# A change to a kernel

A Trainium2 kernel in Tile for eight cores. Each change is traced through the code before it is run; then its result is given, and at the end why.

## The inputs

From the reference program:

~~~python
kernel_name = 'mk_conv_seq_d2_conv_nchw256_492b0d'
~~~

The reference program's inputs, by name, type and shape, before any split over the cores:

~~~text
x: bfloat16 [16, 256, 32, 32]
L0_conv_w_qkv: bfloat16 [768, 256]
L0_conv_w_proj: bfloat16 [256, 256]
L0_conv_b_proj: bfloat16 [256]
L0_conv_g1: bfloat16 [256]
L0_conv_beta1: bfloat16 [256]
L0_conv_g2: bfloat16 [256]
L0_conv_beta2: bfloat16 [256]
L0_conv_w1: bfloat16 [1024, 256]
L0_conv_b1: bfloat16 [1024]
L0_conv_w2: bfloat16 [256, 1024]
L0_conv_b2: bfloat16 [256]
L1_conv_wf: bfloat16 [32, 256]
L1_conv_bf: bfloat16 [32]
L1_conv_wg: bfloat16 [32, 256]
L1_conv_bg: bfloat16 [32]
L1_conv_wh: bfloat16 [32, 256]
L1_conv_bh: bfloat16 [32]
L1_conv_wv: bfloat16 [256, 32]
L1_conv_bv: bfloat16 [256]
L1_conv_gamma: bfloat16 [1]
~~~

## The kernel

This version passes the check below. Parts that the changes do not touch are left out, as marked.

~~~python
from contextlib import contextmanager
from concourse import mybir
from concourse.libnrt import PhysicalAddress, get_dma_mask_from_physical, logical_to_physical_core_id
from concourse.masks import make_identity
F32 = mybir.dt.float32
F32R = mybir.dt.float32r
F16 = mybir.dt.float16
BF16 = mybir.dt.bfloat16
AF = mybir.ActivationFunctionType
OP = mybir.AluOpType
AX = mybir.AxisListType
SHIFT = 36.0
SCALE = 32.0 ** -0.5
def input_shard_spec():
    return {"x": (("core_a", "core_b", "hbm"), None, None, None)}
def kernel(tc, ins, outs):
    nc = tc.nc
    nc.scalar.preload_act_table_set("natural_log_exp_and_others")
    with (
        tc.manual_schedule(engines={mybir.EngineType.PE}),
        tc.sbuf_pool(name="const", bufs=1) as cp,
    ):
        k = Kernel(tc, nc, ins, outs, cp)
        with k.space("main"):
            k.build()
        with tc.If(k.unsafe != 0, preferred_fallthrough_block=False):
            k.recompute()
        with k.space("tail"):
            k.tail()
def drain(g):
    for _ in g:
        pass
class Feed:
    def __init__(self, *lanes):
        self.lanes = [list(l) for l in lanes]
    def step(self):
        for lane in self.lanes:
            while lane:
                try:
                    next(lane[0])
                    break
                except StopIteration:
                    lane.pop(0)
    def drain(self):
        while any(self.lanes):
            self.step()
class Kernel:
    def __init__(self, tc, nc, ins, outs, cp):
        self.tc, self.nc, self.ins, self.out = tc, nc, ins, outs[0]
        self.cp = cp
        self.spid = nc.sync.partition_id()
        self.q, self.k, self.rs = {}, {}, {}
        self.o = {}
        self.fa, self.ga, self.hs = {}, {}, {}
        self.flip, self.then = False, None
        self.units, self.wide, self.flags = [], False, set()
        self.slow = False
        self.groups = 0
        self.y2 = {(0, n): self.ct("y2%d" % n, [128, 2, 512], F32R) for n in range(2)}
        self.ob = [self.ct("ob0", [128, 2, 2, 512], BF16)]
        self.sums = self.ct("sums", [128, 16], F32)
        self.recs = self.ct("recs", [128, 16], F32)
        nc.gpsimd.memset(self.recs[:], 0.0)
    @contextmanager
    def space(self, name):
        with self.tc.sbuf_pool(name=name, bufs=1) as self.wp, self.tc.psum_pool(name=name + "p", bufs=1) as self.pp:
            yield
    def ct(self, name, shape, dt):
        return self.cp.tile(shape, dt, name=name)
    def wt(self, tag, shape, dt, bufs):
        return self.wp.tile(shape, dt, name=tag, tag=tag, bufs=bufs)
    def ps_s(self):
        return self.pp.tile([128, 1024], F32, name="s", tag="s", bufs=2)
    def ps_a(self):
        return self.pp.tile([128, 1024], F32, name="acc", tag="acc", bufs=1)
    def t4(self, shape, dt=F32R):
        return (self.wp if self.slow else self.cp).tile(shape, dt, name="t4", tag="t4", bufs=4)
    def pair(self):
        if self.wide:
            t = self.ps_s()
            return t[:, 0:512], t[:, 512:1024]
        return self.ps_f()[:], self.ps_f()[:]
    def pb(self):
        if self.wide:
            self.flip = not self.flip
            return self.ps_f()[:] if self.flip else self.ps_s()[:, 0:512]
        return self.ps_f()[:]
    def ps_f(self, dt=F32):
        return self.pp.tile([128, 512 if dt == F32 else 1024], dt, name="f", tag="f", bufs=2)
    def mm(self, out, l, r, start=True, stop=True):
        self.nc.tensor.matmul(out, l, r, start=start, stop=stop)
    def mm2(self, o0, o1, t0, t1, start=True, stop=True):
        for o, t in ((o0, t0), (o1, t1)):
            for j, (l, r) in enumerate(t):
                self.mm(o, l, r, j == 0 and start, j == len(t) - 1 and stop)
    def build(self):
        self.load()
        self.consts()
        drain(self.stats(0))
        self.wqkv([0, 2])
        drain(self.qk(0, 0))
        self.wqkv([4, 5])
        self.vscale(0)
        drain(self.vproj(0, 0))
        f0 = Feed([self.rest0(), self.stats(1), self.qk(1, 0), self.prep2(), self.qk(1, 1), self.rest1()])
        f1 = Feed(
            [self.vproj(1, 3), self.ffn(0, 0), self.sync("y2"), self.l1a(0)],
            [self.idle(8), self.ffn(0, 1), self.set("y2")],
        )
        f2 = Feed([self.gate(104), self.ffn(1, 0)])
        for pr in range(4):
            for qh in range(2):
                self.group(0, pr, qh)
        for qh in range(2):
            for pr in range(4):
                self.group(1, pr, qh)
        self.l1units(0)
        f = self.ffn(1, 1)
        f3 = Feed([self.gate(132), f])
        self.run({0: (f0,), 72: (f1, f2), 127: (f3, f3)}, {60: (f0,), 126: (f1, f2)})
        self.wide = True
        next(f)
        self.flush()
        for _ in range(2):
            next(f)
        self.check()
        drain(f)
    def check(self):
        nc = self.nc
        nc.vector.tensor_scalar(self.sums[64:128, :], self.sums[64:128, :], 2.0**61, None, op0=OP.is_lt)
        nc.vector.tensor_scalar(self.sums[0:64, :], self.recs[0:64, :], 2.0**61, None, op0=OP.is_lt)
        nc.vector.tensor_reduce(self.recs[:, 0:1], self.sums[:], axis=AX.X, op=OP.min)
        flag = self.ct("flag", [2, 2], mybir.dt.int32)
        p = self.ps_a()
        nc.tensor.matmul(p[0:2, 0:2], self.recs[:, 0:2], self.one1[:], start=True, stop=True)
        nc.vector.tensor_scalar(flag[0:1, :], p[0:1, 0:2], 127.5, None, op0=OP.is_lt)
        self.unsafe = nc.values_load(flag[0:1, 0:1], skip_runtime_bounds_check_because="only compared with zero")
    def tail(self):
        self.wide = True
        ev = [[self.wt("ev%d%d" % (i, n), [128, 8, 1024], BF16, 1) for n in range(2)] for i in range(2)]
        self.ob.append(self.wt("ob1", [128, 2, 2, 512], BF16, 1))
        groups = [list(range(8))]
        with self.tc.collective(replica_groups=groups, shared_outs=[e[:] for v in ev for e in v], sems=4) as cc:
            self.second(cc, ev)
    def second(self, cc, ev):
        f = self.l1b()
        next(f)
        self.send(cc, 0, (0, 1), ev[0])
        next(f)
        self.then = lambda n: self.send(cc, 1, (n,), ev[1])
        self.units, self.later = [], []
        self.l1units(1)
        s, p = {}, {}
        def front(n):
            s[n] = self.scores(self.units[n])
        def exp(n):
            p[n] = self.wt("p", [128, 1024], F32R, 5)
            self.nc.scalar.activation(p[n][:], s.pop(n)[:], AF.Exp)
        front(0)
        exp(0)
        for n in range(8):
            if n < 7:
                front(n + 1)
            if n < 2:
                next(f)
                next(f)
            if n:
                self.av(self.units[n - 1], p.pop(n - 1))
            if n == 2:
                drain(f)
            if n < 7:
                exp(n + 1)
            self.step_later()
        self.av(self.units[7], p.pop(7))
        self.flush()
    def recompute(self):
        wt = self.wt
        self.wide, self.slow = False, True
        for i in range(2):
            with self.tc.sbuf_pool(name="again%d" % i, bufs=1) as op:
                self.o[i, 0], self.o[i, 1] = (op.tile([128, 1024], F32R, name="os%d" % k) for k in range(2))
                with self.space("exact%d" % i):
                    drain(self.stats(i))
                    self.vscale(i)
                    for g in range(2):
                        drain(self.qk(i, g))
                        for pr in (2 * g, 2 * g + 1):
                            self.v[pr] = wt("v", [128, 8, 224], F32R, 1)
                            self.vfill(self.v[pr])
                            drain(self.vproj(i, pr))
                            for j in range(8):
                                self.exact(i, pr, j)
                with self.space("rest%d" % i):
                    drain(self.ffn(i, 0))
                    drain(self.ffn(i, 1))
                    if i == 0:
                        drain(self.l1a(0))
                        self.units = []
                        self.l1units(0)
                        self.run()
                        self.flush()
        self.slow = False
    def exact(self, i, pr, j):
        nc, wt = self.nc, self.wt
        c = slice(128 * j, 128 * j + 128)
        acc = self.ps_a()
        m = wt("m", [128, 2], F32, 1)
        for h in range(2):
            r = slice(64 * h, 64 * h + 64)
            s = self.ps_s()
            for n in range(2):
                ks = slice(512 * n, 512 * n + 512)
                self.mm(s[:, ks], self.q[i, pr][r, c], self.k[i, pr][r, ks])
            nc.vector.reduce_max(m[:, h : h + 1], s[:], axis=AX.X)
            nc.vector.tensor_scalar(m[:, h : h + 1], m[:, h : h + 1], -SCALE, None, op0=OP.mult)
            p = wt("pe", [128, 1024], F32, 1)
            nc.scalar.activation(p[:], s[:], AF.Exp, bias=m[:, h : h + 1], scale=SCALE)
            pt = wt("pt", [128, 8, 128], F32R, 1)
            for k0 in (0, 4):
                f = self.ps_f()
                for k in range(4):
                    nc.tensor.transpose(
                        f[:, 128 * k : 128 * k + 128], p[:, 128 * (k0 + k) : 128 * (k0 + k) + 128], self.id32[:]
                    )
                nc.vector.tensor_copy(pt[:, k0 : k0 + 4, :], f[:].rearrange("p (k c) -> p k c", k=4))
            for kt in range(8):
                self.mm(
                    acc[:, 0:128], self.v[pr][:, kt, 96 * h : 96 * h + 128], pt[:, kt, :],
                    h == 0 and kt == 0, h == 1 and kt == 7,
                )
        t = wt("at", [128, 128], F32, 1)
        nc.vector.tensor_copy(t[:], acc[:, 0:128])
        nc.scalar.activation(t[64:128, :], t[64:128, :], AF.Ln)
        rl = wt("rl", [64, 128], F32, 1)
        nc.scalar.activation(rl[:], t[64:128, :], AF.Exp, scale=-1.0)
        r0 = 64 * (pr % 2)
        nc.vector.tensor_tensor(self.o[i, pr // 2][r0 : r0 + 64, c], t[0:64, :], rl[:], op=OP.mult)
    def rest0(self):
        for pr in range(1, 4):
            yield from self.vproj(0, pr)
        self.wqkv([1, 3])
        yield
        yield from self.qk(0, 1)
    def idle(self, n):
        for _ in range(n):
            yield
    def set(self, f):
        self.flags.add(f)
        yield
    def sync(self, f):
        while f not in self.flags:
            yield
    def gate(self, n):
        while self.n < n:
            yield
    def rest1(self):
        self.vscale(1)
        for pr in range(3):
            yield from self.gate(16 * pr + 24)
            yield from self.vproj(1, pr)
    def load(self):
        nc, ins, ct, wt = self.nc, self.ins, self.ct, self.wt
        na = wt("y", [128, 2048], BF16, 2)
        nc_ = wt("y", [128, 2048], BF16, 2)
        nb = wt("hr", [128, 4096], BF16, 1)
        def part(t, a, b, c):
            return t[:, a : a + b * c].rearrange("p (b c) -> p b c", b=b)
# ... lines 268 to 292 left out
        nc.sync.dma_start(self.w2_n, ins["L0_conv_w2"][:, :].rearrange("(j p) c -> p j c", p=128))
        self.wfgh_n = wt("yb", [32, 3, 256], BF16, 2)
        for j, n in enumerate("fgh"):
            nc.sync.dma_start(self.wfgh_n[:, j, :], ins["L1_conv_w" + n][:, :])
        self.wv_n = ct("wv_n", [128, 2, 32], BF16)
        nc.sync.dma_start(self.wv_n[:], ins["L1_conv_wv"][:, :].rearrange("(j p) c -> p j c", p=128))
    def consts(self):
        nc, ct, ins = self.nc, self.ct, self.ins
        self.vinit()
        self.id32 = ct("id32", [128, 128], F32)
        make_identity(nc, self.id32[:])
        self.idh = ct("idh", [128, 128], F16)
        nc.vector.tensor_copy(self.idh[:], self.id32[:])
        onesf = ct("onesf", [128, 128], F32)
        nc.vector.memset(onesf[:], 1.0 / 256.0)
        self.ones_b = ct("ones_b", [128, 128], BF16)
        nc.vector.tensor_copy(self.ones_b[:], onesf[:])
        self.ones_r = ct("ones_r", [128, 128], F32R)
        nc.vector.tensor_copy(self.ones_r[:], onesf[:])
        self.one1 = ct("one1", [128, 2], F32)
        nc.vector.memset(self.one1[:], 1.0)
        self.vecs = ct("vecs", [128, 32], BF16)
        v = self.vecs
        nc.gpsimd.memset(v[:], 0.0)
        def col(c, n, k, p=128, p0=0):
            nc.gpsimd.dma_start(v[p0 : p0 + p, c : c + k], ins[n][:].rearrange("(j p) -> p j", p=p))
        col(0, "L0_conv_b_proj", 2)
        col(2, "L0_conv_b1", 8)
        col(10, "L0_conv_b2", 2)
        col(12, "L1_conv_bv", 2)
        for p0 in (0, 64):
            nc.gpsimd.memset(v[p0 + 32 : p0 + 64, 15:16], 1.0)
            col(14, "L1_conv_bf", 1, 32, p0)
            col(15, "L1_conv_bg", 1, 32, p0)
        col(16, "L1_conv_bh", 1, 32)
        nc.gpsimd.dma_start(v[:, 17:18], ins["L1_conv_gamma"][:].partition_broadcast(128))
        self.bqkv = ct("bqkv", [128, 6], F32)
        self.wqh = ct("wqh", [128, 2, 768], F16)
        self.wql = ct("wql", [128, 2, 768], F16)
        self.wmean = ct("wmean", [128, 6], F32)
    def wqkv(self, js):
        nc, wt = self.nc, self.wt
        for j in js:
            wg = wt("wg", [128, 256], F32, 2)
            m = self.wmean[:, j : j + 1]
            nc.vector.scalar_tensor_tensor(
                wg[:], self.wq_n[:, j, :], 1.0, self.g1b, op0=OP.mult, op1=OP.mult, accum_out=m
            )
            nc.vector.tensor_scalar(m, m, -1.0 / 256.0, None, op0=OP.mult)
            nc.vector.tensor_scalar(wg[:], wg[:], m, None, op0=OP.add)
            if j not in (2, 3):
                wb = wt("wb", [128, 256], F32, 1)
                nc.vector.scalar_tensor_tensor(
# ... lines 346 to 348 left out
            hl = wt("whl", [128, 2, 256], F16, 2)
            nc.vector.tensor_copy(hl[:, 0, :], wg[:])
            nc.vector.tensor_tensor(hl[:, 1, :], wg[:], hl[:, 0, :], op=OP.subtract)
            p = self.ps_f(F16)
            for e in range(2):
                for k in range(2):
                    c = 256 * e + 128 * k
                    nc.tensor.transpose(p[:, c : c + 128], hl[:, e, 128 * k : 128 * k + 128], self.idh[:])
            pv = p[:, 0:512].rearrange("p (e k c) -> p e k c", e=2, k=2)
            cs = slice(128 * j, 128 * j + 128)
            nc.scalar.copy(self.wqh[:, :, cs], pv[:, 0, :, :])
            nc.vector.tensor_copy(self.wql[:, :, cs], pv[:, 1, :, :])
    def prep2(self):
        nc, ct, wt = self.nc, self.ct, self.wt
        self.vf = ct("vf", [128, 32], F32)
        nc.vector.tensor_copy(self.vf[:], self.vecs[:])
        self.idb = ct("idb", [128, 128], BF16)
        nc.vector.tensor_copy(self.idb[:], self.id32[:])
        self.idr = ct("idr", [128, 128], F32R)
        nc.vector.tensor_copy(self.idr[:], self.id32[:])
        yield
        self.w1T = ct("w1T", [128, 2, 1024], F16)
# ... lines 371 to 406 left out
        self.wfg = ct("wfg", [128, 2, 2, 128], F32R)
        nc.gpsimd.memset(self.wfg[:].bitcast(F32), 0.0)
        self.wh = ct("wh", [128, 2, 32], BF16)
# ... lines 410 to 427 left out
        self.wvT = ct("wvT", [32, 256], F32R)
# ... lines 429 to 432 left out
        self.cb = ct("cb", [128, 2], F32)
# ... lines 434 to 471 left out
        nc, wt = self.nc, self.wt
# ... lines 473 to 485 left out
        nc, wt = self.nc, self.wt
# ... lines 487 to 497 left out
        def spread(dst, row, src, eng):
            for a in range(2):
                for h in range(2):
                    p0 = 64 * a + 32 * h
                    eng.dma_start(
                        dst[a][64 * h + row : 64 * h + row + 32, :].bitcast(F32), src[p0 : p0 + 32, :].bitcast(F32)
                    )
# ... lines 505 to 521 left out
    def vinit(self):
        nc = self.nc
        self.v = [self.wt("v%d" % p, [128, 8, 224], F32R, 1) for p in range(4)]
        for t in self.v:
            self.vfill(t)
    def vfill(self, t):
        nc = self.nc
        nc.gpsimd.memset(t[:].bitcast(F32), 0.0)
        nc.gpsimd.memset(t[:, :, 64:96].bitcast(F32), 1.0)
        nc.gpsimd.memset(t[:, :, 192:224].bitcast(F32), 1.0)
    def vscale(self, i):
        nc = self.nc
        rs = self.rs[i]
        pt = self.ps_f()
        for j in range(8):
            nc.tensor.matmul(
                pt[:, 2 * j : 2 * j + 2], rs[0:1, 128 * j : 128 * j + 128], self.one1[0:1, :], start=True, stop=True
            )
        self.rt = self.wt("rt", [128, 8, 2], F32, 1)
        nc.vector.tensor_copy(self.rt[:], pt[:, 0:16].rearrange("p (j c) -> p j c", j=8))
    def vproj(self, i, pr):
        nc = self.nc
        x = self.x[i]
        p = self.pair()
        for j in range(4):
            t = [
# ... lines 548 to 552 left out
            ]
            self.mm2(p[0][:, 64 * j : 64 * j + 64], p[1][:, 64 * j : 64 * j + 64], t[0], t[1])
        yield
        for n in range(2):
# ... lines 557 to 563 left out
    def proj_x(self, x, c0, n):
        p = self.pb()
        c = 0
        for w in (self.wqh, self.wql):
            for k in range(2):
                self.mm(p, w[:, k, c0 : c0 + 128], x[:, k, 512 * n : 512 * n + 512], c == 0, c == 3)
                c += 1
        return p
    def group(self, i, pr, qh):
        g = {"sub": (i, pr, qh)}
        self.units += [(g, kt) for kt in range(8)]
    def l1units(self, i):
        g = {"l1": i}
        self.units += [(g, u) for u in range(8)]
    def scores(self, u):
        g, kt = u
        t = self.ps_s()
        ks = slice(128 * kt, 128 * kt + 128)
        for h in range(2):
            if "l1" in g:
                fa, ga = self.fa[g["l1"]], self.ga[g["l1"]]
                r, n, j = slice(64 * h, 64 * h + 34), kt // 4, 2 * (kt % 4) + h
                l, r = ga[r, 128 * j : 128 * j + 128], fa[r, 512 * n : 512 * n + 512]
            else:
                i, pr, qh = g["sub"]
                l = self.k[i, pr][64 * h : 64 * h + 64, ks]
                r = self.q[i, pr][64 * h : 64 * h + 64, 512 * qh : 512 * qh + 512]
            self.mm(t[:, 512 * h : 512 * h + 512], l, r)
        return t
    def av(self, u, p):
        g, kt = u
        if kt == 0:
            g["acc"] = self.ps_a()
        if "l1" in g:
            n, hs = kt // 4, self.hs[g["l1"]]
            a = g["acc"][0:64, 512 * n : 512 * n + 512]
            for h in range(2):
                j = 2 * (kt % 4) + h
                self.mm(a, hs[:, j, :], p[:, 512 * h : 512 * h + 512], j == 0, j == 7)
            if kt % 4 == 3:
                self.later.append(self.l1c(g["l1"], n, a))
            return
        v = self.v[g["sub"][1]]
        for h in range(2):
            for r in range(2):
                self.mm(
                    g["acc"][:, 512 * r : 512 * r + 512], v[64 * r : 64 * r + 64, kt, 96 * h : 96 * h + 128],
                    p[64 * r : 64 * r + 64, 512 * h : 512 * h + 512], kt == 0 and h == 0, kt == 7 and h == 1,
                )
        if kt == 7:
            self.later.append(self.finish(g))
    def run(self, feeds={}, drains={}):
        nc, units = self.nc, self.units
        self.later = []
        s, p, feed = {0: self.scores(units[0])}, {}, ()
        done = 0
        for n, u in enumerate(units):
            self.n = n
            if n in drains:
                self.n = 999
                for f in drains[n]:
                    f.drain()
                self.n = n
            feed = feeds.get(n, feed)
            if n + 1 < len(units):
                s[n + 1] = self.scores(units[n + 1])
            for f in feed:
                f.step()
            due = 3 if n > 2 and units[n - 2][1] == 0 else 2
            while done <= n - due:
                self.av(units[done], p.pop(done))
                done += 1
            p[n] = self.wt("p", [128, 1024], F32R, 5)
            if "l1" in u[0]:
                nc.scalar.activation(p[n][:], s.pop(n)[:], AF.Exp)
            else:
                nc.scalar.activation(p[n][:], s.pop(n)[:], AF.Exp, bias=-SHIFT, scale=SCALE)
            self.step_later()
        for m in range(done, len(units)):
            self.av(units[m], p.pop(m))
            self.step_later()
    def step_later(self):
        for g in list(self.later):
            if next(g, 1):
                self.later.remove(g)
    def flush(self):
        for g in self.later:
            drain(g)
        self.later = []
    def finish(self, g):
        nc, wt = self.nc, self.wt
        acc = g["acc"]
        i, pr, qh = g["sub"]
        if (i, 0) not in self.o:
            for k in range(2):
                self.o[i, k] = wt("ot", [128, 1024], F32R, 2)
        t = wt("at", [128, 512], F32, 1)
        nc.vector.tensor_copy(t[:], acc[:, 0:512])
        gi = self.groups
        self.groups += 1
        nc.vector.scalar_tensor_tensor(
            t[:], acc[:, 512:1024], 1.0, t[:], op0=OP.mult, op1=OP.add, accum_out=self.sums[:, gi : gi + 1]
        )
        nc.vector.tensor_scalar(t[64:128, :], t[64:128, :], 2.0**-62, 2.0**62, op0=OP.max, op1=OP.min)
        if (i, pr, qh) != (1, 3, 1):
            yield
            yield
        rl = wt("rl", [128, 512], F32, 1)
        nc.scalar.activation(rl[64:128, :], t[64:128, :], AF.Ln)
        nc.scalar.activation(
            rl[0:64, :], rl[64:128, :], AF.Exp, scale=-1.0, accum_out=self.recs[0:64, gi : gi + 1]
        )
        r0 = 64 * (pr % 2)
        nc.vector.tensor_tensor(
            self.o[i, pr // 2][r0 : r0 + 64, 512 * qh : 512 * qh + 512], t[0:64, :], rl[0:64, :], op=OP.mult
        )
    def ffn(self, i, n):
        nc, wt = self.nc, self.wt
        x = self.x[i]
        last = (i, n) == (1, 1) and not self.slow
        c = slice(512 * n, 512 * n + 512)
        y = wt("y", [128, 2, 512], F32, 2)
        yr = wt("yb", [128, 2, 512], BF16, 2)
        sq = wt("sqh", [128, 2, 512], F32R, 2)
        for m in range(2):
            p = self.ps_f()
            for k in range(2):
                self.mm(p[:], self.wpT[:, k, 128 * m : 128 * m + 128], self.o[i, k][:, c], k == 0, k == 1)
            yield
            nc.vector.scalar_tensor_tensor(
                y[:, m, :], p[:], self.bproj[:, m : m + 1], x[:, m, c], op0=OP.add, op1=OP.add
            )
            (nc.vector if last else nc.gpsimd).tensor_copy(yr[:, m, :], y[:, m, :])
            nc.scalar.activation(sq[:, m, :], y[:, m, :], AF.Square)
        yield
        rs = wt("lnt", [128, 512], F32, 2)
        yield from self.rstd(yr, sq, rs[:], rs)
        yh = wt("yb", [128, 2, 512], F16, 2)
        for m in range(2):
            nc.vector.tensor_tensor(yh[:, m, :], y[:, m, :], rs[:], op=OP.mult)
        yield
        if n == 1 and i == 0 and not self.slow:
            h = [wt("kp", [128, 4, 512], F16, 5), wt("qp", [128, 4, 512], F16, 5)]
            hr = [h[f // 4][:, f % 4, :] for f in range(8)]
        else:
            h = wt("hr", [128, 8, 512], F16, 1)
            hr = [h[:, f, :] for f in range(8)]
        if last:
            yield from self.ffn_wide(i, n, y, yh, hr)
            return
        for f in range(8):
            p = self.pb()
            for k in range(2):
                self.mm(p, self.w1T[:, k, 128 * f : 128 * f + 128], yh[:, k, :], k == 0, k == 1)
            yield
            if f % 2:
                nc.scalar.activation(hr[f], p, AF.Relu, bias=self.b1[:, f : f + 1])
            else:
                nc.vector.tensor_scalar(hr[f], p, self.b1[:, f : f + 1], 0.0, op0=OP.add, op1=OP.max)
        if (i, n) not in self.y2:
            self.y2[i, n] = self.t4([128, 2, 512])
        y2 = self.y2[i, n]
        for m in range(2):
            p = self.pb()
            for f in range(8):
                self.mm(p, self.w2T[:, f, 128 * m : 128 * m + 128], hr[f], f == 0, f == 7)
                if f == 3:
                    yield
            yield
            nc.vector.scalar_tensor_tensor(
                y2[:, m, :], p, self.vf[:, 10 + m : 11 + m], y[:, m, :], op0=OP.add, op1=OP.add
            )
    def ffn_wide(self, i, n, y, yh, hr):
        nc = self.nc
        y2 = self.y2[i, n] = self.t4([128, 2, 512])
        o = self.ps_f(), self.ps_f()
        def second(f):
            for m in range(2):
                self.mm(o[m][:], self.w2T[:, f, 128 * m : 128 * m + 128], hr[f], f == 0, f == 7)
        for f in range(0, 8, 2):
            s = self.ps_s()
            for e in range(2):
                for k in range(2):
                    self.mm(
                        s[:, 512 * e : 512 * e + 512], self.w1T[:, k, 128 * (f + e) : 128 * (f + e) + 128], yh[:, k, :],
                        k == 0, k == 1,
                    )
            nc.vector.tensor_scalar(hr[f], s[:, 0:512], self.b1[:, f : f + 1], 0.0, op0=OP.add, op1=OP.max)
            nc.scalar.activation(hr[f + 1], s[:, 512:1024], AF.Relu, bias=self.b1[:, f + 1 : f + 2])
            yield
            if f:
                second(f - 2)
                second(f - 1)
        second(6)
        second(7)
        for m in range(2):
            nc.vector.scalar_tensor_tensor(
                y2[:, m, :], o[m][:], self.vf[:, 10 + m : 11 + m], y[:, m, :], op0=OP.add, op1=OP.add
            )
    def l1a(self, i):
        nc, wt = self.nc, self.wt
        y2b = wt("hr", [128, 2, 1024], BF16, 1)
        if i not in self.fa:
            self.fa[i], self.ga[i] = self.t4([128, 1024]), self.t4([128, 1024])
            self.hs[i] = self.cp.tile([128, 8, 64], F32R, name="hs%d" % i)
        fa, ga, hs = self.fa[i], self.ga[i], self.hs[i]
        for j, d in ((0, fa), (1, ga)):
            p = self.pair()
            self.fg(i, j, p)
            yield
            for n in range(2):
                b = self.vf[:, 14 + j : 15 + j]
                nc.vector.tensor_scalar(d[:, 512 * n : 512 * n + 512], p[n], b, None, op0=OP.add)
        nc.gpsimd.memset(hs[:, :, 32:64].bitcast(F32), 1.0)
        yield
        for n in range(2):
            nc.gpsimd.tensor_copy(y2b[:, :, 512 * n : 512 * n + 512], self.y2[i, n][:].bitcast(F32))
        mx = wt("mx", [128, 8, 2], F32, 1)
        for j in range(8):
            p = self.pair()
            self.by_query(fa, ga, j, p)
            yield
            for h in range(2):
                nc.vector.reduce_max(mx[:, j, h : h + 1], p[h], axis=AX.X)
        p = self.pair()
        self.hproj(y2b, p)
        yield
        for n in range(2):
            nc.vector.tensor_copy(hs[:, 4 * n : 4 * n + 4, 0:32], p[n][:, 0:128].rearrange("p (j c) -> p j c", j=4))
        nc.vector.tensor_tensor(mx[:, :, 0], mx[:, :, 0], mx[:, :, 1], op=OP.max)
        mhl = wt("mhl", [128, 8, 2], F32R, 1)
        for n in range(2):
            yield from self.maxrow(fa, mx[:, 4 * n : 4 * n + 4, 0], mhl[:, 4 * n : 4 * n + 4, :], n)
    def fg(self, i, j, p):
        t = [[(self.wfg[:, k, j, :], self.y2[i, n][:, k, :]) for k in range(2)] for n in range(2)]
        self.mm2(p[0], p[1], t[0], t[1])
    def by_query(self, fa, ga, j, p):
        for h in range(2):
            r = slice(64 * h, 64 * h + 32)
            self.mm(p[h], fa[r, 128 * j : 128 * j + 128], ga[r, 512 * h : 512 * h + 512])
    def hproj(self, y2b, p):
        for j in range(4):
            t = [[(y2b[:, k, 512 * n + 128 * j : 512 * n + 128 * j + 128], self.wh[:, k, :]) for k in range(2)] for n in range(2)]
            self.mm2(p[0][:, 32 * j : 32 * j + 32], p[1][:, 32 * j : 32 * j + 32], t[0], t[1])
    def maxrow(self, fa, mx, mhl, n):
        nc = self.nc
        nc.vector.tensor_scalar(mhl[:, :, 0], mx, -1.0, None, op0=OP.mult)
        nc.vector.scalar_tensor_tensor(
            mhl[:, :, 1], mx, -1.0, mhl[:, :, 0].bitcast(F32), op0=OP.mult, op1=OP.subtract
        )
        yield
        p = self.ps_f()
        for j in range(4):
            self.mm(p[0:2, 128 * j : 128 * j + 128], mhl[:, j, :], self.idr[:])
        yield
        c = slice(512 * n, 512 * n + 512)
        nc.vector.tensor_copy(fa[32:34, c], p[0:2, :])
        nc.scalar.copy(fa[96:98, c], p[0:2, :])
    def l1b(self):
        nc, wt = self.nc, self.wt
        y2b = wt("hr", [128, 2, 1024], BF16, 1)
        fa, ga = self.fa[1], self.ga[1] = wt("fa", [128, 1024], F32R, 1), wt("ga", [128, 1024], F32R, 1)
        hs = self.hs[1] = wt("hs1", [128, 8, 64], F32R, 1)
        nc.gpsimd.memset(hs[:, :, 32:64].bitcast(F32), 1.0)
        for j, d in ((0, fa), (1, ga)):
            p = self.pair()
            self.fg(1, j, p)
            b = self.vf[:, 14 + j : 15 + j]
            nc.vector.tensor_scalar(d[:, 0:512], p[0], b, None, op0=OP.add)
            nc.scalar.activation(d[:, 512:1024], p[1], AF.Identity, bias=b)
        for n in range(2):
            nc.scalar.copy(y2b[:, :, 512 * n : 512 * n + 512], self.y2[1, n][:].bitcast(F32))
        yield
        mx = wt("mx", [128, 8, 2], F32, 1)
        mhl = wt("mhl", [128, 8, 2], F32R, 1)
        for j in range(4):
            p = self.ps_s()
            self.by_query(fa, ga, j, (p[:, 0:512], p[:, 512:1024]))
            nc.vector.reduce_max(mx[:, j, 0:1], p[:], axis=AX.X)
        p = self.ps_f()[:], self.ps_f()[:]
        self.hproj(y2b, p)
        for n in range(2):
            nc.scalar.copy(hs[:, 4 * n : 4 * n + 4, 0:32], p[n][:, 0:128].rearrange("p (j c) -> p j c", j=4))
        drain(self.maxrow(fa, mx[:, 0:4, 0], mhl[:, 0:4, :], 0))
        yield
        for j in range(4, 8):
            p = self.ps_f()[:], self.ps_f()[:]
            self.by_query(fa, ga, j, p)
            for h in range(2):
                nc.vector.reduce_max(mx[:, j, h : h + 1], p[h], axis=AX.X)
            yield
        nc.vector.tensor_tensor(mx[:, 4:8, 0], mx[:, 4:8, 0], mx[:, 4:8, 1], op=OP.max)
        drain(self.maxrow(fa, mx[:, 4:8, 0], mhl[:, 4:8, :], 1))
    def l1c(self, i, n, acc):
        nc, wt = self.nc, self.wt
        c = slice(512 * n, 512 * n + 512)
        rl = wt("rl", [128, 512], F32, 1)
        xn = wt("at", [128, 512], F32R, 1)
        nc.scalar.activation(rl[32:64, :], acc[32:64, :], AF.Ln)
        nc.scalar.activation(rl[0:32, :], rl[32:64, :], AF.Exp, scale=-1.0)
        nc.vector.tensor_tensor(xn[0:32, :], acc[0:32, :], rl[0:32, :], op=OP.mult)
        p = self.ps_f(), self.ps_f()
        for m in range(2):
            self.mm(p[m][:], self.idr[:], self.y2[i, n][:, m, :], True, False)
        yield
        yield
        for m in range(2):
            self.mm(p[m][:], self.wvT[:, 128 * m : 128 * m + 128], xn[0:32, :], False, True)
        nc.vector.tensor_scalar(self.ob[i][:, n, 0, :], p[0][:], self.cb[:, 0:1], None, op0=OP.add)
        nc.scalar.activation(self.ob[i][:, n, 1, :], p[1][:], AF.Identity, bias=self.cb[:, 1:2])
        if self.then:
            self.then(n)
    def send(self, cc, i, ns, ev):
        nc, tc, ob = self.nc, self.tc, self.ob[i]
        for arm in tc.SwitchCoreId([mybir.EngineType.Pool], n=128):
            r = arm.logical % 8
            root = PhysicalAddress.from_phys(
                logical_to_physical_core_id(arm.logical - r, arm.node_id_4), node_id=arm.node_id_4
            )
            mask = get_dma_mask_from_physical(arm.pa.phys, root.phys)
            if not r:
                cc.wait_entry_barrier(synchronizes=[])
            for n in ns:
                if r:
                    cc.remote_dma(
                        ev[n][:, r, :], ob[:, n, :, :].rearrange("p m c -> p (m c)"), remote_sem=cc.sems[2 * i + n],
                        pid=root.pnc, routing_id=root.rid, dma_engine_mask=mask,
                    )
                else:
                    cc.wait_inc(cc.sems[2 * i + n], self.arrivals(arm), acquire=[ev[n][:]])
        with tc.If(self.spid == 0):
            for n in ns:
                for r in range(8):
                    t = ev[n][:, r, :] if r else ob[:, n, :, :].rearrange("p m c -> p (m c)")
                    nc.sync.dma_start(
                        self.out[2 * r + i, :, 16 * n : 16 * n + 16, :].rearrange("(m p) a b -> p m (a b)", p=128),
                        t.rearrange("p (m c) -> p m c", m=2),
                    )
    @staticmethod
    def arrivals(arm):
        return sum(
            bin(
                get_dma_mask_from_physical(logical_to_physical_core_id(arm.logical + r, arm.node_id_4), arm.pa.phys)
            ).count("1")
            for r in range(1, 8)
        )
~~~

## The check

Each version is built for the chip and then run in the instruction-level simulator with its race detector on. The run must end, and the outputs must be finite and agree with the reference within bounds. A version can fail by a data race, a semaphore race, a deadlock, NaN or inf, wrong values, a read of memory that it has not written, or a refusal by the build. The simulator fills memory that was never written with NaN and refuses most reads of bytes that still belong to an earlier tile. Tile gives a tile its slot at its first write; tiles of one tag take their slots in the order in which the code first writes them, while other ready work may be reordered; a deadlock over slots is found when the kernel is built. The race detector takes semaphore waits and drains, with what follows from them, as order. Queue order serves between TensorE's matmuls and transposes, except in the row-tile case below; on another engine it does not order a compute instruction's write after an earlier compute instruction's read, whatever the distance. It also counts as data races, when nothing orders them, two engines on one PSUM bank and 32-partition quadrant, reads included; two matmuls from different row tiles of one tiling mode into one bank and quadrant; and two Pool instructions in which different Q7 cores both read or both write the same 16 partitions, the cores being counted from each operand's start partition. A wait on an engine's compute instruction covers its earlier compute instructions. Most reads of SBUF or PSUM bytes last written under another tensor's name are refused, padding included.

## Change 1, to the kernel above

~~~diff
--- before.py
+++ after.py
@@ -30,6 +30,10 @@
 def drain(g):
     for _ in g:
         pass
+def take(g, n):
+    for _ in range(n):
+        next(g)
+        yield
 class Feed:
     def __init__(self, *lanes):
         self.lanes = [list(l) for l in lanes]
@@ -116,15 +120,25 @@
                 self.group(1, pr, qh)
         self.l1units(0)
         f = self.ffn(1, 1)
-        f3 = Feed([self.gate(132), f])
+        f3 = Feed([self.gate(133), take(f, 3), self.idle(1), take(f, 1)])
         self.run({0: (f0,), 72: (f1, f2), 127: (f3, f3)}, {60: (f0,), 126: (f1, f2)})
         self.wide = True
+        g = self.l1pre()
+        next(f)
+        self.finish_run(1)
+        next(g)
+        next(f)
         next(f)
         self.flush()
-        for _ in range(2):
-            next(f)
+        next(g)
+        next(f)
+        next(g)
+        next(f)
+        next(g)
+        next(f)
         self.check()
         drain(f)
+        drain(g)
     def check(self):
         nc = self.nc
         nc.vector.tensor_scalar(self.sums[64:128, :], self.sums[64:128, :], 2.0**61, None, op0=OP.is_lt)
@@ -144,12 +158,13 @@
             self.second(cc, ev)
     def second(self, cc, ev):
         f = self.l1b()
+        self.units, self.later = [], []
+        self.l1units(1)
+        self.units[0][0]["acc"] = self.ps_a()
         next(f)
         self.send(cc, 0, (0, 1), ev[0])
         next(f)
         self.then = lambda n: self.send(cc, 1, (n,), ev[1])
-        self.units, self.later = [], []
-        self.l1units(1)
         s, p = {}, {}
         def front(n):
             s[n] = self.scores(self.units[n])
@@ -198,7 +213,10 @@
                         self.units = []
                         self.l1units(0)
                         self.run()
+                        self.finish_run()
                         self.flush()
+                    else:
+                        drain(self.l1pre())
         self.slow = False
     def exact(self, i, pr, j):
         nc, wt = self.nc, self.wt
@@ -303,12 +321,12 @@
         make_identity(nc, self.id32[:])
         self.idh = ct("idh", [128, 128], F16)
         nc.vector.tensor_copy(self.idh[:], self.id32[:])
-        onesf = ct("onesf", [128, 128], F32)
-        nc.vector.memset(onesf[:], 1.0 / 256.0)
+        onesf = self.wt("wg", [128, 256], F32, 2)[:, 0:128]
+        nc.vector.memset(onesf, 1.0 / 256.0)
         self.ones_b = ct("ones_b", [128, 128], BF16)
-        nc.vector.tensor_copy(self.ones_b[:], onesf[:])
+        nc.vector.tensor_copy(self.ones_b[:], onesf)
         self.ones_r = ct("ones_r", [128, 128], F32R)
-        nc.vector.tensor_copy(self.ones_r[:], onesf[:])
+        nc.vector.tensor_copy(self.ones_r[:], onesf)
         self.one1 = ct("one1", [128, 2], F32)
         nc.vector.memset(self.one1[:], 1.0)
         self.vecs = ct("vecs", [128, 32], BF16)
@@ -592,7 +610,7 @@
         return t
     def av(self, u, p):
         g, kt = u
-        if kt == 0:
+        if kt == 0 and "acc" not in g:
             g["acc"] = self.ps_a()
         if "l1" in g:
             n, hs = kt // 4, self.hs[g["l1"]]
@@ -601,7 +619,7 @@
                 j = 2 * (kt % 4) + h
                 self.mm(a, hs[:, j, :], p[:, 512 * h : 512 * h + 512], j == 0, j == 7)
             if kt % 4 == 3:
-                self.later.append(self.l1c(g["l1"], n, a))
+                (self.later if g["l1"] else self.held).append(self.l1c(g["l1"], n, a))
             return
         v = self.v[g["sub"][1]]
         for h in range(2):
@@ -614,7 +632,7 @@
             self.later.append(self.finish(g))
     def run(self, feeds={}, drains={}):
         nc, units = self.nc, self.units
-        self.later = []
+        self.later, self.held = [], []
         s, p, feed = {0: self.scores(units[0])}, {}, ()
         done = 0
         for n, u in enumerate(units):
@@ -639,8 +657,13 @@
             else:
                 nc.scalar.activation(p[n][:], s.pop(n)[:], AF.Exp, bias=-SHIFT, scale=SCALE)
             self.step_later()
-        for m in range(done, len(units)):
-            self.av(units[m], p.pop(m))
+        self.left = [(units[m], p.pop(m)) for m in range(done, len(units))]
+    def finish_run(self, later=0):
+        for u in self.left:
+            self.av(*u)
+        self.left = []
+        self.later, self.held = self.held, []
+        for _ in range(later):
             self.step_later()
     def step_later(self):
         for g in list(self.later):
@@ -681,6 +704,8 @@
         nc, wt = self.nc, self.wt
         x = self.x[i]
         last = (i, n) == (1, 1) and not self.slow
+        if last:
+            self.y2[i, n] = self.t4([128, 2, 512])
         c = slice(512 * n, 512 * n + 512)
         y = wt("y", [128, 2, 512], F32, 2)
         yr = wt("yb", [128, 2, 512], BF16, 2)
@@ -735,7 +760,7 @@
             )
     def ffn_wide(self, i, n, y, yh, hr):
         nc = self.nc
-        y2 = self.y2[i, n] = self.t4([128, 2, 512])
+        y2 = self.y2[i, n]
         o = self.ps_f(), self.ps_f()
         def second(f):
             for m in range(2):
@@ -786,7 +811,8 @@
             for h in range(2):
                 nc.vector.reduce_max(mx[:, j, h : h + 1], p[h], axis=AX.X)
         p = self.pair()
-        self.hproj(y2b, p)
+        for n in range(2):
+            self.hproj(y2b[:, :, 512 * n : 512 * n + 512], p[n])
         yield
         for n in range(2):
             nc.vector.tensor_copy(hs[:, 4 * n : 4 * n + 4, 0:32], p[n][:, 0:128].rearrange("p (j c) -> p j c", j=4))
@@ -803,8 +829,8 @@
             self.mm(p[h], fa[r, 128 * j : 128 * j + 128], ga[r, 512 * h : 512 * h + 512])
     def hproj(self, y2b, p):
         for j in range(4):
-            t = [[(y2b[:, k, 512 * n + 128 * j : 512 * n + 128 * j + 128], self.wh[:, k, :]) for k in range(2)] for n in range(2)]
-            self.mm2(p[0][:, 32 * j : 32 * j + 32], p[1][:, 32 * j : 32 * j + 32], t[0], t[1])
+            for k in range(2):
+                self.mm(p[:, 32 * j : 32 * j + 32], y2b[:, k, 128 * j : 128 * j + 128], self.wh[:, k, :], k == 0, k == 1)
     def maxrow(self, fa, mx, mhl, n):
         nc = self.nc
         nc.vector.tensor_scalar(mhl[:, :, 0], mx, -1.0, None, op0=OP.mult)
@@ -819,31 +845,65 @@
         c = slice(512 * n, 512 * n + 512)
         nc.vector.tensor_copy(fa[32:34, c], p[0:2, :])
         nc.scalar.copy(fa[96:98, c], p[0:2, :])
+    def l1pre(self):
+        nc, wt = self.nc, self.wt
+        if 1 not in self.fa:
+            self.fa[1], self.ga[1] = self.t4([128, 1024]), self.t4([128, 1024])
+            self.hs[1] = self.ct("hs1", [128, 8, 64], F32R)
+            self.mx = self.ct("mx1", [128, 8, 2], F32)
+        fa, ga, hs = self.fa[1], self.ga[1], self.hs[1]
+        y = self.y2[1, 0]
+        y2b = wt("yb", [128, 2, 512], BF16, 2)
+        nc.gpsimd.memset(hs[:, :, 32:64].bitcast(F32), 1.0)
+        nc.gpsimd.tensor_copy(y2b[:], y[:].bitcast(F32))
+        p = self.ps_f()[:], self.ps_f()[:]
+        for j in range(2):
+            for k in range(2):
+                self.mm(p[j], self.wfg[:, k, j, :], y[:, k, :], k == 0, k == 1)
+        yield
+        nc.vector.tensor_scalar(fa[:, 0:512], p[0], self.vf[:, 14:15], None, op0=OP.add)
+        nc.scalar.activation(ga[:, 0:512], p[1], AF.Identity, bias=self.vf[:, 15:16])
+        self.maxes(0, 0, self.ps_a())
+        yield
+        self.maxes(2, 0, self.ps_a())
+        yield
+        p = self.ps_a()
+        self.hproj(y2b, p)
+        yield
+        nc.scalar.copy(hs[:, 0:4, 0:32], p[:, 0:128].rearrange("p (j c) -> p j c", j=4))
+    def maxes(self, j0, h, p):
+        for a in range(2):
+            r = slice(64 * a, 64 * a + 32)
+            c = 128 * (j0 + a)
+            self.mm(p[:, 512 * a : 512 * a + 512], self.fa[1][r, c : c + 128], self.ga[1][r, 512 * h : 512 * h + 512])
+        self.nc.vector.tensor_reduce(
+            self.mx[:, j0 : j0 + 2, h : h + 1], p[:].rearrange("p (a c) -> p a c", a=2), axis=AX.X, op=OP.max
+        )
+    def warm(self, n):
+        for _ in range(n):
+            self.mm(self.units[0][0]["acc"][64:128, 512:1024], self.ones_b[:, 0:64], self.x[0][:, 0, 0:512])
     def l1b(self):
         nc, wt = self.nc, self.wt
-        y2b = wt("hr", [128, 2, 1024], BF16, 1)
-        fa, ga = self.fa[1], self.ga[1] = wt("fa", [128, 1024], F32R, 1), wt("ga", [128, 1024], F32R, 1)
-        hs = self.hs[1] = wt("hs1", [128, 8, 64], F32R, 1)
-        nc.gpsimd.memset(hs[:, :, 32:64].bitcast(F32), 1.0)
-        for j, d in ((0, fa), (1, ga)):
-            p = self.pair()
-            self.fg(1, j, p)
-            b = self.vf[:, 14 + j : 15 + j]
-            nc.vector.tensor_scalar(d[:, 0:512], p[0], b, None, op0=OP.add)
-            nc.scalar.activation(d[:, 512:1024], p[1], AF.Identity, bias=b)
-        for n in range(2):
-            nc.scalar.copy(y2b[:, :, 512 * n : 512 * n + 512], self.y2[1, n][:].bitcast(F32))
-        yield
-        mx = wt("mx", [128, 8, 2], F32, 1)
+        y2b = wt("y2b", [128, 2, 512], BF16, 1)
+        fa, ga, hs, mx = self.fa[1], self.ga[1], self.hs[1], self.mx
+        y = self.y2[1, 1]
+        p = self.pair()
+        for j in range(2):
+            for k in range(2):
+                self.mm(p[j], self.wfg[:, k, j, :], y[:, k, :], k == 0, k == 1)
+        nc.scalar.activation(ga[:, 512:1024], p[1], AF.Identity, bias=self.vf[:, 15:16])
+        nc.vector.tensor_scalar(fa[:, 512:1024], p[0], self.vf[:, 14:15], None, op0=OP.add)
+        nc.scalar.copy(y2b[:], y[:].bitcast(F32))
+        self.warm(3)
+        yield
         mhl = wt("mhl", [128, 8, 2], F32R, 1)
-        for j in range(4):
-            p = self.ps_s()
-            self.by_query(fa, ga, j, (p[:, 0:512], p[:, 512:1024]))
-            nc.vector.reduce_max(mx[:, j, 0:1], p[:], axis=AX.X)
-        p = self.ps_f()[:], self.ps_f()[:]
+        for j in (0, 2):
+            self.maxes(j, 1, self.ps_s())
+        p = self.ps_f()
         self.hproj(y2b, p)
-        for n in range(2):
-            nc.scalar.copy(hs[:, 4 * n : 4 * n + 4, 0:32], p[n][:, 0:128].rearrange("p (j c) -> p j c", j=4))
+        nc.scalar.copy(hs[:, 4:8, 0:32], p[:, 0:128].rearrange("p (j c) -> p j c", j=4))
+        self.warm(3)
+        nc.vector.tensor_tensor(mx[:, 0:4, 0], mx[:, 0:4, 0], mx[:, 0:4, 1], op=OP.max)
         drain(self.maxrow(fa, mx[:, 0:4, 0], mhl[:, 0:4, :], 0))
         yield
         for j in range(4, 8):
@@ -851,6 +911,7 @@
             self.by_query(fa, ga, j, p)
             for h in range(2):
                 nc.vector.reduce_max(mx[:, j, h : h + 1], p[h], axis=AX.X)
+            self.warm(2)
             yield
         nc.vector.tensor_tensor(mx[:, 4:8, 0], mx[:, 4:8, 0], mx[:, 4:8, 1], op=OP.max)
         drain(self.maxrow(fa, mx[:, 4:8, 0], mhl[:, 4:8, :], 1))
@@ -862,15 +923,19 @@
         nc.scalar.activation(rl[32:64, :], acc[32:64, :], AF.Ln)
         nc.scalar.activation(rl[0:32, :], rl[32:64, :], AF.Exp, scale=-1.0)
         nc.vector.tensor_tensor(xn[0:32, :], acc[0:32, :], rl[0:32, :], op=OP.mult)
-        p = self.ps_f(), self.ps_f()
+        if i:
+            p = self.ps_f()[:], self.ps_f()[:]
+        else:
+            t = self.ps_s()
+            p = t[:, 0:512], t[:, 512:1024]
         for m in range(2):
-            self.mm(p[m][:], self.idr[:], self.y2[i, n][:, m, :], True, False)
+            self.mm(p[m], self.idr[:], self.y2[i, n][:, m, :], True, False)
         yield
         yield
         for m in range(2):
-            self.mm(p[m][:], self.wvT[:, 128 * m : 128 * m + 128], xn[0:32, :], False, True)
-        nc.vector.tensor_scalar(self.ob[i][:, n, 0, :], p[0][:], self.cb[:, 0:1], None, op0=OP.add)
-        nc.scalar.activation(self.ob[i][:, n, 1, :], p[1][:], AF.Identity, bias=self.cb[:, 1:2])
+            self.mm(p[m], self.wvT[:, 128 * m : 128 * m + 128], xn[0:32, :], False, True)
+        nc.vector.tensor_scalar(self.ob[i][:, n, 0, :], p[0], self.cb[:, 0:1], None, op0=OP.add)
+        nc.scalar.activation(self.ob[i][:, n, 1, :], p[1], AF.Identity, bias=self.cb[:, 1:2])
         if self.then:
             self.then(n)
     def send(self, cc, i, ns, ev):
~~~

### Trace

1. The diff, in order.
- `take(g, n)`: a new generator that forwards n steps.
- `build`: f3 gates at 133, then three steps, one idle, one step. After `run` come `l1pre`, `finish_run(1)`, interleaved `next(f)`/`next(g)`, then `check` and both drains.
- `second`: units are built earlier, and the accumulator (PSUM tag "acc") is taken before `l1b`.
- `recompute`: `finish_run()` for i = 0, `drain(self.l1pre())` for i = 1.
- `consts`: `onesf` becomes columns 0:128 of a "wg" tile.
- `av`, `run`, `finish_run`: l1 generators of sample 0 go to `held`, leftover units to `left`.
- `ffn`/`ffn_wide`: `y2[1,1]` is made at the start of `ffn`.
- `l1a`, `hproj`: one half per call.
- `l1pre`: `fa[1]`, `ga[1]` from tag "t4", `hs1` and `mx1` from the const pool; "yb", "f" and "acc" tiles.
- `maxes`, `warm`, `l1b`: new scratch matmuls, the second half in the tail, the old "fa"/"ga" tags gone.
- `l1c`: sample 0 uses an "s" tile, sample 1 two "f" tiles.

2. f3. There are 16 x 8 + 8 = 136 units, n from 0 to 135. `(f3, f3)` steps twice per n. At 133 the gate ends and f steps 1 and 2 run; at 134 step 3, then the idle; at 135 step 4. After `run`, f makes step 5 before `finish_run`, steps 6 and 7 before `flush`, steps 8 to 10 before `check`. `ffn(1, 1)` has three yields, then those of `rstd` (left out), one more, then four in `ffn_wide`.

3. `finish_run(1)` moves two l1c generators to `later` and steps both, so both "s" slots are held until `flush` issues the `wvT` matmuls. Would a third "s" write come before `flush`? It would if `ffn_wide` began by step 7, that is, if `rstd` yielded fewer than three times. `rstd` is left out, so nothing is claimed here.

4. `onesf`. `nc.vector.memset(onesf, 1.0 / 256.0)` writes exactly the 128 columns that the two copies read. Later "wg" tiles are written over all 256 columns by `scalar_tensor_tensor` before they are read. No unwritten byte is read.

5. `hproj`. With `y2b[:, :, 512 * n : ...]`, j = 3 reads columns 384:512 of the half, the same bytes as 512n + 384 before. Output columns 96:128 go to `p[n]`. In `l1pre`, `p` is the whole acc tile and `p[:, 0:128]` lies in its first bank. Shapes agree.

6. `maxes`. `p[:, 512 * a : ...]` gives each row tile (rows 0:32 and 64:96) its own bank, 512 fp32 = 2 KiB. The two row tiles therefore do not share a bank. `reduce` writes `[128, 2, 1]` into `mx`. For j0 = 0 and 2 with h = 0, then h = 1 in the tail, columns 0 and 1 of rows 0 to 3 are all written before the `max`. For j = 4 to 7 both columns are written in `l1b`.

7. `warm` writes partitions 64:128 of the accumulator's second bank; `av` writes partitions 0:64. Both are TensorE, the quadrants differ, and `l1c` reads partitions 0:64 only. The operands `ones_b` and `self.x[0]` are old tiles. The dtype of `x` against bf16 `ones_b` rests on `load`; `x` meets F16 weights in `proj_x`, so 2-byte types meet here.

8. Tag "t4". `t4` is untouched: `tile(shape, dtype, name="t4", tag="t4", bufs=4)`, each 4 KiB per partition. Who uses it? Before, in the printed lines: `fa[0]` and `ga[0]` in `l1a(0)`, `y2[1,0]` in `ffn(1, 0)`, `y2[1,1]`. `y2[0,n]` come from `ct` in `__init__`. That is four tiles of the printed lines in four slots. Now `l1pre` asks `self.fa[1], self.ga[1] = self.t4(...), self.t4(...)` in the main space, with `slow` False, so from `cp`: six such tiles in four slots.

9. Order of first writes. `fa[0]`, `ga[0]` and `y2[1,0]` are written during `run`, through f1 and f2, both drained at 126. Then `fa[1]` is first written by `nc.vector.tensor_scalar(fa[:, 0:512], ...)` in the second `next(g)`, and `ga[1]` by the activation after it. `y2[1,1]` is written only at the end of `ffn_wide`, although its `tile()` call is earlier. The first three hold three slots, `fa[1]` takes the fourth, and `ga[1]` is the fifth.

10. Can one of the first three be released by then? In main, `fa[0]` and `ga[0]` are last read by `scores` of the eight l1 units, all issued inside `run`. That alone would free two slots in time.

11. But are there later accessors? `recompute` for i = 0 runs `drain(self.l1a(0))`. There `if i not in self.fa` is false, as `self.fa[0]` was set in main, so `fa, ga, hs = self.fa[i], self.ga[i], self.hs[i]` names the same tiles and writes them by `tensor_scalar(d[...])`. `l1units(0)` and `self.run()` then read them. Both are traced inside the `tc.If`, after main. A release waits for all accessors of its tile, so those of `fa[0]` and `ga[0]` come after the If.

12. `y2[1,0]` is no way out: it is written again by `ffn(1, 0)` in `recompute` and read by `l1c(1, 0)` in the tail. `fa[1]` too is read by `scores` in the tail. No slot of the tag comes free before the If.

13. Could `ga[1]`'s write simply wait until after the If? `maxes(0, 0, ...)` reads `self.ga[1]` on TensorE in the same `next(g)`. TensorE is under `manual_schedule`, so its code order stands. The matmul in `check`, into `p[0:2, 0:2]`, comes later, and `self.unsafe` comes from it through `flag` and `values_load`. `tc.If(k.unsafe != 0)` needs that value. Cycle: `ga[1]` waits for the release of a "t4" tile, the release for the If, the If for `check`'s matmul, and that matmul for `maxes`, which waits for `ga[1]`. The branch taken at run time does not matter, since slots are settled while building.

14. Remaining places. `hs1` (2 KiB) and `mx1` (64 B) are written before reading: `hs[:, 4:8, 0:32]` in `l1b`, `[:, 0:4]` in `l1pre`, columns 32:64 by the memset. `send` and its semaphores are unchanged.

15. Weighing. The "s" question of step 3 is open, and would also be a cycle over slots. The "t4" cycle follows from printed lines and holds on every schedule: six such tiles, four slots, with all the early holders used again inside the If or after it. The build is forecast to find that `ga[1]` can never get a slot, which is a deadlock.

Verdict before the run: it deadlocks (chance of passing: 6 in 100).

### Result

The version deadlocked.

~~~text
concourse.bass_interp.DeadlockException: Deadlock detected!
Tile t4_2804 (needed by I-2831, InstActivation from kernel.py::865) is waiting for a slot of tag 't4' (without tag= or offset=, a tile's tag is its name) of pool 'const' (bufs=4); all of that tag's slots are held by t4_2221, t4_2222, t4_2584, t4_2803.
If the tiles on a line above must be live at the same time, raise bufs= for their tag or give some of them another tag.
Core 0, ins I-2833, InstMatmult from kernel.py::95 deadlocked waiting for instruction I-2831, InstActivation from kernel.py::865 to complete in instruction I-2833
Core 0, ins I-2834, InstMatmult from kernel.py::95 deadlocked waiting for instruction I-2831, InstActivation from kernel.py::865 to complete in instruction I-2834
Core 0, ins I-2834, InstMatmult from kernel.py::95 deadlocked waiting for instruction I-2833, InstMatmult from kernel.py::95 to start in instruction I-2834
Core 0, ins I-2835, InstTensorReduce from kernel.py::879 deadlocked waiting for instruction I-2834, InstMatmult from kernel.py::95 to complete in instruction I-2835
Core 0, ins I-2835, InstTensorReduce from kernel.py::879 deadlocked waiting for instruction I-2833, InstMatmult from kernel.py::95 to complete in instruction I-2835
Core 0, ins I-2840, InstMatmult from kernel.py::95 deadlocked waiting for instruction I-2834, InstMatmult from kernel.py::95 to start in instruction I-2840
Core 0, ins I-2843, InstMatmult from kernel.py::95 deadlocked waiting for instruction I-2841, InstMatmult from /op
~~~

## Trying a fix

Steps 8 to 13 found this fault. I-2831 is `ga[1]`'s activation, for t4_2804; the holders t4_2221, t4_2222, t4_2584 and t4_2803 are `fa[0]`, `ga[0]`, `y2[1,0]` and `fa[1]`. I-2833 and I-2834 are the `maxes` matmuls. The message is cut after I-2841.

~~~diff
--- before.py
+++ after.py
@@ -849,5 +849,5 @@
         nc, wt = self.nc, self.wt
         if 1 not in self.fa:
-            self.fa[1], self.ga[1] = self.t4([128, 1024]), self.t4([128, 1024])
+            self.fa[1], self.ga[1] = self.fa[0], self.ga[0]
             self.hs[1] = self.ct("hs1", [128, 8, 64], F32R)
             self.mx = self.ct("mx1", [128, 8, 2], F32)
~~~

Four such "t4" tiles remain for four slots. Sample 0's scores are issued before `l1pre` overwrites the shared pair; `recompute` finishes sample 0 before its own `l1pre`. The passing version needs `rstd` to yield at least three times for its eleven steps, so `ffn_wide` begins at step 8, after `flush`, which settles step 3. `hs1` and `mx1` still add 2,112 bytes against 512 saved, so space is the main risk, with the acc handover around `check` next. Chance of passing: 72 in 100.

The patched version passed the check.

The run confirms that the "t4" tiles fit and that the space total and the accumulator handover near `check` hold in this build; the patched version was not run on a chip. The patch cures the fault for the check. It gives up only separate `fa` and `ga` tiles for the two samples: `l1pre` now waits for sample 0's last reads, whose score matmuls `run` has already issued.

## Why change 1 failed

The deciding rule is part of Tile: a tile's slot is released only after all its accessors, those inside a `tc.If` included, whichever branch is taken at run time. The cycle itself follows from the code. Before the change, `fa[1]` and `ga[1]` came from tags of the tail's pool, so four such tiles filled the four slots and the reuse in `recompute` did no damage. Sharing the pair restores that count.

On a chip. The build stops while the instructions are being ordered, so no program exists and nothing reaches a chip.

The trace in hindsight. Steps 8 to 13 decided it and hold: six "t4" tiles of the printed lines ask for four slots, `fa[0]` and `ga[0]` are used again inside the `tc.If`, and TensorE order ties `check` to `ga[1]`.

Step 3's "s" doubt rested on `rstd`, which is left out. By the printed yields, `ffn_wide` begins at step 5 plus the yields of `rstd`, so by step 7 only with fewer than three. The patched version keeps those lines and passes, so no such cycle arises there. Step 7's dtype remark leaned on `load`; the patched version keeps `warm` and is accepted.

To carry over. When a change draws more tiles from a tag of fixed slots, list every later use of the tiles already holding them, including a rarely taken branch whose condition depends on the instruction now waiting for a slot.
